# A change to a kernel

A Trainium2 kernel in raw Bass. Each change is traced through the code before it is run; then its result is given, and at the end why.

## The inputs

From the reference program:

~~~python
kernel_name = 'mk_metaformer_d1_conv_nhwc512_r4_fe1062'
_drawn_inputs = setup_inputs
def setup_inputs(seed: int=0):
    np.random.seed(seed)
    _w = jnp.asarray
    def _rec_inputs():
        import jax
        import jax.numpy as jnp
        _gk = jax.random.key(seed)
        x = -0.000125 + 0.9999 * jax.random.normal(jax.random.fold_in(_gk, 1), (16, 16, 16, 128), jnp.float32)
        return x
    x = _rec_inputs()
    def _L0_conv_setup():
        import jax, jax.numpy as jnp
        import numpy as np
        B, H, W, C = (16, 16, 16, 128)
        DIM, VDIM = (64, 64)
        key = jax.random.key(seed)
        ks = jax.random.split(key, 5)
        s = 0.02
        return {'x': jax.random.normal(ks[0], (B, H, W, C), jnp.float32), 'Wq': jax.random.normal(ks[1], (C, DIM), jnp.float32) * s, 'bq': jnp.zeros((DIM,), jnp.float32), 'Wk': jax.random.normal(ks[2], (C, VDIM), jnp.float32) * s, 'bk': jnp.zeros((VDIM,), jnp.float32), 'Wv': jax.random.normal(ks[3], (C, VDIM), jnp.float32) * s, 'bv': jnp.zeros((VDIM,), jnp.float32), 'Wr': jax.random.normal(ks[4], (DIM, C), jnp.float32) * s, 'br': jnp.zeros((C,), jnp.float32)}
    _L0_conv_all = _L0_conv_setup()
    _L0_conv_in = {k: v for k, v in _L0_conv_all.items() if k in ('Wq', 'bq', 'Wk', 'bk', 'Wv', 'bv', 'Wr', 'br')}
    del _L0_conv_all
    def _L0_ffn_setup():
        import jax, jax.numpy as jnp
        import numpy as np
        NUM_EXPERTS = 8
        TOP_K = 2
        key = jax.random.key(seed)
        ks = jax.random.split(key, 6)
        B, S, D, F, E = (2, 512, 128, 384, NUM_EXPERTS)
        scale = 0.02
        return {'x': jax.random.normal(ks[0], (B, S, D), dtype=jnp.float32), 'Wg': jax.random.normal(ks[1], (D, E), dtype=jnp.float32) * scale, 'W1': jax.random.normal(ks[2], (E, D, F), dtype=jnp.float32) * scale, 'W2': jax.random.normal(ks[3], (E, F, D), dtype=jnp.float32) * scale, 'W3': jax.random.normal(ks[4], (E, D, F), dtype=jnp.float32) * scale, 'b3': jax.random.normal(ks[5], (E, F), dtype=jnp.float32) * scale}
    _L0_ffn_all = _L0_ffn_setup()
    _L0_ffn_in = {k: v for k, v in _L0_ffn_all.items() if k in ('Wg', 'W1', 'W2', 'W3', 'b3')}
    del _L0_ffn_all
    return {'x': x, 'L0_conv_Wq': _L0_conv_in['Wq'], 'L0_conv_bq': _L0_conv_in['bq'], 'L0_conv_Wk': _L0_conv_in['Wk'], 'L0_conv_bk': _L0_conv_in['bk'], 'L0_conv_Wv': _L0_conv_in['Wv'], 'L0_conv_bv': _L0_conv_in['bv'], 'L0_conv_Wr': _L0_conv_in['Wr'], 'L0_conv_br': _L0_conv_in['br'], 'L0_ffn_Wg': _L0_ffn_in['Wg'], 'L0_ffn_W1': _L0_ffn_in['W1'], 'L0_ffn_W2': _L0_ffn_in['W2'], 'L0_ffn_W3': _L0_ffn_in['W3'], 'L0_ffn_b3': _L0_ffn_in['b3']}
def setup_inputs(seed=0):
    import zlib
    import numpy as np
    out = dict(_drawn_inputs(seed))
    spreads = {'L0_conv_bq': (0.0, 0.8),
     'L0_conv_bk': (0.0, 0.8),
     'L0_conv_bv': (0.0, 0.8),
     'L0_conv_br': (0.0, 0.1)}
    factors = {'L0_conv_Wq': 8.0,
     'L0_conv_Wk': 8.0,
     'L0_conv_Wv': 8.0,
     'L0_conv_Wr': 8.0,
     'L0_ffn_Wg': 8.0,
     'L0_ffn_W1': 7.884,
     'L0_ffn_W2': 7.832,
     'L0_ffn_W3': 7.863,
     'L0_ffn_b3': 8.0}
    for name, (base, spread) in spreads.items():
        noise = np.random.default_rng([zlib.crc32(name.encode()), seed]).standard_normal(out[name].shape)
        drawn = base * np.exp(spread * noise) if base else spread * noise
        out[name] = jnp.asarray(drawn.astype(out[name].dtype))
    for name, factor in factors.items():
        out[name] = (out[name] * factor).astype(out[name].dtype)
    return out
~~~

## The kernel

This version passes the check below. Parts that the changes do not touch are left out, as marked.

~~~python
from contextlib import ExitStack
import concourse.bass as bass
from concourse import mybir
F32 = mybir.dt.float32
F32R = mybir.dt.float32r
BF16 = mybir.dt.bfloat16
I32 = mybir.dt.int32
U32 = mybir.dt.uint32
ALU = mybir.AluOpType
ACT = mybir.ActivationFunctionType
AX = mybir.AxisListType
P = 128
LN_C_EPS = 1e-6
LN_T_EPS = 1e-5
def ds(start, size):
    return slice(start, start + size) if isinstance(start, int) else bass.ds(start, size)
class Step:
    def __init__(self, pair, offset):
        self.pair, self.offset = pair, offset
        self.par = offset % 2
        self.half = pair + offset // 2
        self.n = pair * 2 + offset
    def shift(self, k):
        return Step(self.pair, self.offset + k)
class Slot:
# ... lines 26 to 28 left out
        self.par = offset % 2
        self.ring = offset % ring
        self.round = rnd + offset // ring
    def shift(self, k):
        return Slot(self.rnd, self.offset + k, self.size, self.tiles)
    def has(self, k):
        return not isinstance(self.n, int) or 0 <= self.n + k < self.tiles
def build(nc, x, Wq, bq, Wk, bk, Wv, bv, Wr, br, Wg, W1, W2, W3, b3, out):
    B, H, W, C = x.shape
    TOK = B * H * W
    NT = TOK // P
    DIM = Wq.shape[1]
    VDIM = Wk.shape[1]
    E, _, F = W1.shape
    TPU = 4
    NU = NT // TPU
# ... lines 45 to 50 stand in the diff
    LOADED_FIRST = 3
    EARLY = 3
    ROW = P + 2
# ... lines 54 to 58 left out
    assert IMG == 2 * P and C == P and 2 * DIM == P and 2 * VDIM == P and NU % 2 == 0
# ... lines 60 to 63 left out
    result_rows = nc.dram_tensor("result_rows", [K * TOK + (E + SPARE) * P, P], F32)
    with ExitStack() as ctx:
        def sb(name, shape, dt=F32):
            return ctx.enter_context(nc.sbuf_tensor(name, shape, dt))
        def sem(name):
            return ctx.enter_context(nc.semaphore(name))
        bank = [ctx.enter_context(nc.psum_tensor(f"bank{i}", [P, 512], F32)) for i in range(8)]
        ident = sb("ident", [P, P])
        earlier = sb("earlier", [P, P], BF16)
# ... lines 73 to 80 left out
        eps = sb("eps", [P, 2, TPU])
        pad_rows = sb("pad_rows", [P, E + SPARE, ROW])
        wkv = sb("wkv", [P, P])
# ... lines 84 to 101 stand in the diff
        b3_all = sb("b3_all", [P, E, F])
        x_all = sb("x_all", [P, NT, C])
        x1_all = x_all
        stats = sb("stats", [P, 2, TPU, 6])
        mean_var = sb("mean_var", [P, 2, TPU, 2])
        var_eps = sb("var_eps", [P, 2, TPU])
# ... lines 108 to 110 left out
        rstd = sb("rstd", [P, 2, TPU])
        shift = sb("shift", [P, 2, TPU])
        xn = [sb(f"xn{i}", [P, TPU, C]) for i in range(2)]
        xn_t = sb("xn_t", [P, TPU * P])
# ... lines 115 to 117 left out
        exp_sum = sb("exp_sum", [P, 2])
        inv_sum = sb("inv_sum", [P, 2])
# ... lines 120 to 128 stand in the diff
        chosen = sb("chosen", [P, K, TPU, E])
        member = sb("member", [P, TPU, E], BF16)
# ... lines 131 to 136 stand in the diff
        place = sb("place", [P, TPU, E])
        place_of = sb("place_of", [P, K * TPU, E])
# ... lines 139 to 158 left out
        ring_upi = sb("ring_upi", [1, RING], I32)
        before_last = sb("before_last", [1, RING], I32)
# ... lines 161 to 166 stand in the diff
        act_hi = [sb(f"act_hi{i}", [P, F], F32R) for i in range(2)]
        act_lo = [sb(f"act_lo{i}", [P, F], F32R) for i in range(2)]
        w_flat = w_all[:].rearrange("p e j f -> p (e j f)")
        UC = TPU * C
        both = w_flat[:, 0:NU * K * UC]
        ys = [w_flat[:, NU * K * UC + i * P:NU * K * UC + (i + 1) * P] for i in range(RESULTS)]
        assert NU * K * UC + RESULTS * P <= E * 3 * F
# ... lines 174 to 179 left out
        small_in = sem("small_in")
# ... lines 181 to 189 left out
        wqr_ps = sem("wqr_ps")
        wqr_sb = sem("wqr_sb")
# ... lines 192 to 194 left out
        shift_ready = sem("shift_ready")
# ... lines 196 to 203 left out
        kv_ps = sem("kv_ps")
# ... lines 205 to 211 left out
        mix_ps = sem("mix_ps")
        mix_sb = sem("mix_sb")
# ... lines 214 to 222 stand in the diff
        rank_ps = sem("rank_ps")
        rows_ready = sem("rows_ready")
# ... lines 225 to 237 left out
        waited_dve = sem("waited_dve")
# ... lines 239 to 267 left out
        RANK = TPU * E
# ... lines 269 to 273 left out
        def at_least(eng, semaphore, value):
            if not (isinstance(value, int) and value <= 0):
                eng.wait_ge(semaphore, value)
        def wait_in_front(eng, own, *waits):
            for semaphore, value in waits:
                eng.wait_ge(semaphore, value)
            eng.sem_inc(own, 1)
        def exists(u):
            return 0 <= u.n < NU
# ... lines 283 to 294 left out
        def run_slots(eng, head, tail, before, load=None):
# ... lines 296 to 313 left out
        def pad_region(eng, e):
            n_rows = eng.value_load(count_i[0:1, e:e + 1], min_val=0, max_val=TOK)
            eng.dma_start(sorted_rows[ds(n_rows + e * REGION, P), :], pad_rows[:, e, :]).then_inc(pads_in, 16)
# ... lines 317 to 325 left out
        def _(sp):
            def load_x(u):
                at_least(sp, x_in[u.par], u.half * 16)
                sp.dma_start(x_all[:, ds(u.n * TPU, TPU), :].rearrange("p (b s) c -> p b (s c)", s=2),
                             x_tok[:, ds(u.n * 2, 2), :]).then_inc(x_in[u.par], 16)
            load_x(Step(0, 0))
            for dst, src in ((wkv[:, 0:VDIM], Wk), (wkv[:, VDIM:P], Wv),
                             (bkv[0:VDIM, :], bk.unsqueeze(1)), (bkv[VDIM:P, :], bv.unsqueeze(1))):
                sp.dma_start(dst, src).then_inc(kv_in, 16)
# ... lines 335 to 346 left out
            sp.dma_start(b3_all[:].rearrange("p e f -> p (e f)"),
                         b3.rearrange("e f -> (e f)").partition_broadcast(P)).then_inc(b3_in, 16)
# ... lines 349 to 352 left out
            def free_rows(u):
                sp.wait_ge(scattered[u.par], u.half * (16 * SCATTERS) + 16 * SCATTERS)
# ... lines 355 to 363 left out
            def load_rows(q, b):
# ... lines 365 to 367 left out
                if isinstance(s, int) and s == 0:
                    sp.wait_ge(pads_in, 16 * (E + SPARE))
                    sp.wait_ge(scattered[0], 16 * SCATTERS * (NU // 2))
# ... lines 371 to 375 left out
                sp.dma_start(xs[b][:], sorted_rows[ds(first, P), :]).then_inc(xs_in[b], 16)
# ... lines 377 to 383 left out
            def load_results(u, k):
                at_least(sp, y_in[u.ring][k], u.round * 16)
                src = result_rows[ds(u.n * TPU * P + k * TOK, TPU * P), :]
                sp.dma_start(both[:, ds((u.n * K + k) * UC, UC)].rearrange("p (b m) -> p b m", b=2),
                             src.rearrange("(b p s) c -> p b (s c)", p=P, s=2)).then_inc(y_in[u.ring][k], 16)
# ... lines 389 to 403 left out
        def _(pe):
            def transpose_wq():
                pe.wait_ge(proj_in, 16 * 3)
# ... lines 407 to 415 stand in the diff
                for t in range(TPU):
                    last = nc.tensor.transpose(bank[0][:, t * P:(t + 1) * P], xn[u.par][:, t, :], ident[:])
                last.then_inc(xnt_ps, 1)
            def project_kv(u):
                pe.wait_ge(xnt_sb, u.n + 1)
                at_least(pe, exp_done, u.n)
                nc.tensor.matmul(bank[1][:], wkv[:], xn_t[:], start=True, stop=True).then_inc(kv_ps, 1)
            def transpose_probs(u):
                wait_in_front(pe, waited_pe, (probs_ready, u.n + 1), *([(pk_sb, u.n)] if exists(u.shift(-1)) else []))
# ... lines 425 to 429 left out
            def weigh_tokens(u):
                pe.wait_ge(pk_sb, u.n + 1)
                at_least(pe, mix_sb, u.n)
                for m in range(2):
                    for s in range(2):
                        last = nc.tensor.matmul(bank[3][:, m * VDIM:(m + 1) * VDIM], xn[u.par][:, 2 * m + s, :],
                                                pk[:, 2 * m + s, :], start=(s == 0), stop=(s == 1))
                last.then_inc(xk_ps, 1)
            def mix_channels(u):
# ... lines 439 to 478 stand in the diff
                                 seen[:].unsqueeze(1).broadcast_to([P, TPU, E]), start=False, stop=False)
                for t in range(TPU - 1):
                    rest = TPU - 1 - t
                    last = nc.tensor.matmul(o[:, (t + 1) * E:TPU * E].rearrange("p (t e) -> p t e", e=E), all_ones[:],
                                            member[:, t:t + 1, :].broadcast_to([P, rest, E]),
                                            start=False, stop=(rest == 1))
                last.then_inc(rank_ps, 1)
            def keep_busy(n, o=bank[7]):
                for _ in range(n):
# ... lines 488 to 519 stand in the diff
            keep_busy(10)
            pe.wait_ge(pool_consts, POOL_CONSTS)
            pe.wait_ge(kv_in, 16 * 4)
            run_units(iteration)
            pe.wait_ge(rows_ready, NU)
# ... lines 525 to 529 left out
            def transpose_rows(s):
                at_least(pe, xs_lo_ready, s.n)
                pe.wait_ge(xs_in[s.ring], 16 * s.round + 16)
                nc.tensor.transpose(bank[0][:, 0:P], xs[s.ring][:, 0:P], ident[:]).then_inc(xst_ps, 1)
            def up(s, e):
                if not s.has(1):
                    pe.wait_ge(xs_lo_ready, s.n + 1)
                for j in range(2):
# ... lines 538 to 541 left out
                    nc.tensor.matmul(o, xs_hi[s.par][:], w[1], start=False, stop=True).then_inc((h_ps, g_ps)[j], 1)
# ... lines 543 to 561 left out
            def head(s):
                if s.has(1):
                    transpose_rows(s.shift(1))
                if s.has(0):
                    up(s, experts[s.offset])
            def tail(s):
                if s.has(-1):
                    transpose_act(s.shift(-1))
                if s.has(-2):
                    down(s.shift(-2), experts[s.offset - 2])
            run_slots(pe, head, tail, transpose_rows,
# ... lines 573 to 581 stand in the diff
                act.wait_ge(wq_t_ps, 1)
# ... lines 583 to 592 stand in the diff
            def normalise_x(u):
                act.wait_ge(shift_ready, u.n + 1)
                at_least(act, xk_ps, u.n - 1)
                for t in range(TPU):
                    last = nc.scalar.activation(xn[u.par][:, t, :],
                                                x_all[:, ds(u.n * TPU + t, 1), :].rearrange("p a c -> p (a c)"),
                                                ACT.Identity, bias=shift[:, 0, t:t + 1], scale=rstd[:, 0, t:t + 1])
# ... lines 600 to 606 stand in the diff
                at_least(act, probs_ready, u.n)
                for m in range(2):
                    last = nc.scalar.activation(exps[:, m, :], bank[1][:, m * IMG:(m + 1) * IMG], ACT.Exp,
                                                bias=exp_bias[:, m:m + 1], accum_out=exp_sum[:, m:m + 1])
                last.then_inc(exp_done, 1)
            def normalise_probs(u):
                act.wait_ge(inv_ready, u.n + 1)
                at_least(act, attn_ps, u.n - 1)
# ... lines 615 to 618 left out
            def copy_pk(u):
                act.wait_ge(pk_ps, u.n + 1)
                at_least(act, xk_ps, u.n)
                nc.scalar.activation(pk[:], bank[2][:, 0:TPU * VDIM].rearrange("p (t v) -> p t v", t=TPU),
                                     ACT.Copy).then_inc(pk_sb, 1)
            def copy_xk(u):
                act.wait_ge(xk_ps, u.n + 1)
                at_least(act, mix_ps, u.n)
                nc.scalar.activation(xk[:], bank[3][:, 0:P], ACT.Copy).then_inc(xk_sb, 1)
            def normalise_t(u):
                act.wait_ge(shift_ready, u.n + 4)
                act.wait_ge(rows_free, u.n + 1)
                for t in range(TPU):
                    last = nc.scalar.activation(
                        row_buf[u.par][:, t, :, 0:C],
# ... lines 634 to 643 stand in the diff
                                     w_all[:, ds(u.n, 1), 0:2, :].rearrange("p a j f -> p (a j) f"),
                                     ACT.Copy).then_inc(w_hi_ready, 1)
                nc.scalar.activation(w_down[:, ds(u.n, 1), :, 0, :].rearrange("p a k c -> p (a k) c"),
                                     w_all[:, ds(u.n, 1), 2, :].rearrange("p a (k c) -> p (a k) c", k=KF),
                                     ACT.Copy).then_inc(w_hi_ready, 1)
            def rough_rstd(m):
                act.wait_ge(var_ready, m.n + 1)
                at_least(act, shift_ready, m.n)
                nc.scalar.activation(log_var[:], var_eps[:], ACT.Ln).then_inc(log_steps, 1)
                act.wait_ge(log_steps, m.n + 1)
# ... lines 654 to 660 stand in the diff
                    rough_rstd(later)
                if exists(i):
# ... lines 663 to 670 stand in the diff
                if exists(old):
                    normalise_t(old)
                if exists(later):
# ... lines 674 to 687 stand in the diff
            act.wait_ge(count_ready, 1)
            for e in range(1, E, 2):
                pad_region(act, e)
            act.wait_ge(rows_ready, NU)
            nc.scalar.activation(warm[:], gap_exp[0:1, 0:1], ACT.Silu)
            def copy_rows_t(s):
                act.wait_ge(xst_ps, s.n + 1)
                at_least(act, g_ps, s.n - 1)
                at_least(act, xs_lo_ready, s.n - 1)
                nc.scalar.activation(xs_hi[s.par][:], bank[0][:, 0:P], ACT.Copy).then_inc(xs_hi_ready, 1)
            def silu(s):
                act.wait_ge(h_ps, s.n + 1)
                at_least(act, act_ready, s.n - 1)
                nc.scalar.activation(silu_h[s.par][:], bank[1 + s.par][:, 0:F], ACT.Silu).then_inc(silu_ready, 1)
            def copy_act_t(s):
                act.wait_ge(actt_ps, s.n + 1)
                at_least(act, y_ps, s.n - 1)
                nc.scalar.activation(act_hi[s.par][:], bank[5 + s.par][:, 0:F], ACT.Copy).then_inc(act_hi_ready, 1)
            def scale_result(s):
                act.wait_ge(y_ps, s.n + 1)
                at_least(act, y_sum, s.n - 1)
                nc.scalar.activation(y_parts[s.par][:].rearrange("p a c -> p (a c)"),
                                     bank[7][:, 0:2 * C], ACT.Copy,
                                     scale=xs[s.ring][:, WEIGHT:WEIGHT + 1]).then_inc(y_sb, 1)
# ... lines 712 to 722 left out
            def store(u):
                act.wait_ge(res_ready, u.n + 1)
                act.dma_start(out_tok[:, ds(u.n * 2, 2), :],
                              both[:, ds((u.n * K + 1) * UC, UC)].rearrange("p (b m) -> p b m", b=2)
                              ).then_inc(out_done, 16)
            with act.Fori(0, NU // 2) as q:
                store(Step(q, 0))
                store(Step(q, 1))
            act.wait_ge(out_done, 16 * NU)
        @block.vector
        def _(dve):
            nc.vector.memset(eps[:, 0], LN_C_EPS)
# ... lines 735 to 740 stand in the diff
            nc.vector.tensor_copy(region[:], region_i[:])
            nc.vector.tensor_copy(ring_up[:], ring_upi[:])
            nc.vector.tensor_copy(iota_s[:], iota_si[:]).then_inc(dve_consts, 1)
            def after(ins, semaphore, value):
                ins.then_inc(semaphore, 1)
                dve.wait_ge(semaphore, value)
            def stats_of_x(u):
                wait_in_front(dve, waited_dve, (x_in[u.par], u.half * 16 + 16))
# ... lines 749 to 752 left out
                wait_in_front(dve, waited_dve, (bn_c_steps, u.n * 2 + 1), *mean_var_read(u.n))
# ... lines 754 to 756 left out
            def stats_of_x1(u):
                wait_in_front(dve, waited_dve, (x1_ready, u.n + 1))
# ... lines 759 to 762 left out
                wait_in_front(dve, waited_dve, (bn_t_steps, u.n * 2 + 1), *mean_var_read(u.n + 3))
# ... lines 764 to 766 left out
            def add_eps(m):
# ... lines 768 to 770 left out
                at_least(dve, bn_t_steps, (m.n - 2) * 2)
                nc.vector.tensor_tensor(var_eps[:], mean_var[:, :, :, 1], eps[:], ALU.add).then_inc(var_ready, 1)
            def find_shift(m):
                dve.wait_ge(rough_ready, m.n + 1)
                after(nc.vector.scalar_tensor_tensor(out=newton[0][:], in0=var_eps[:], scalar=-0.5, in1=rough[:],
                                                     op0=ALU.mult, op1=ALU.mult), newton_steps, m.n * 3 + 1)
                after(nc.vector.tensor_tensor(newton[1][:], newton[0][:], rough[:], ALU.mult),
                      newton_steps, m.n * 3 + 2)
# ... lines 779 to 784 stand in the diff
                dve.wait_ge(br_hi_ready, 1)
                nc.vector.tensor_tensor(br_lo[:], br_row[:], br_hi[:].bitcast(F32), ALU.subtract)
                after(nc.vector.tensor_scalar(br_first[:], br_hi[:].bitcast(F32), ident[0:2, 0:1], None, ALU.mult),
                      br_steps, 1)
                nc.vector.scalar_tensor_tensor(out=br_parts[:], in0=br_lo[:].bitcast(F32), scalar=ident[0:2, 1:2],
                                               in1=br_first[:], op0=ALU.mult, op1=ALU.add).then_inc(br_ready, 1)
            def add_mix_bias(u):
# ... lines 792 to 799 stand in the diff
                after(nc.vector.tensor_reduce(neg_max[:], bank[1][:].rearrange("p (m n) -> p m n", m=2), AX.X,
                                              ALU.max, negate=True), max_steps, u.n + 1)
                nc.vector.tensor_scalar(exp_bias[:], neg_max[:], bkv[:, 0:1], bkv[:, 0:1],
                                        ALU.subtract, ALU.add).then_inc(kv_bias, 1)
            def invert_sums(u):
                dve.wait_ge(exp_done, u.n + 1)
                at_least(dve, probs_ready, u.n)
# ... lines 807 to 824 stand in the diff
                    chosen[:], iota_e[:].unsqueeze(1).unsqueeze(1).broadcast_to([P, K, TPU, E]),
                    top_idx[:, :, 0:K].rearrange("p t k -> p k t").unsqueeze(3).broadcast_to([P, K, TPU, E]),
                    ALU.is_equal), pick_steps, u.n * 3 + 3)
                nc.vector.tensor_tensor(member[:], chosen[:, 0], chosen[:, 1], ALU.add).then_inc(member_ready, 1)
            def split_weights(u):
                done = (u.n - EARLY) * 2
                dve.wait_ge(w_hi_ready, done + 1)
                nc.vector.tensor_tensor(w_up[:, ds(u.n, 1), :, 1, :].rearrange("p a j f -> p (a j) f"),
                                        w_all[:, ds(u.n, 1), 0:2, :].rearrange("p a j f -> p (a j) f"),
# ... lines 834 to 836 left out
                nc.vector.tensor_tensor(w_down[:, ds(u.n, 1), :, 1, :].rearrange("p a k c -> p (a k) c"),
                                        w_all[:, ds(u.n, 1), 2, :].rearrange("p a (k c) -> p (a k) c", k=KF),
                                        w_down[:].bitcast(F32)[:, ds(u.n, 1), :, 0, :].rearrange("p a k c -> p (a k) c"),
                                        ALU.subtract).then_inc(w_lo_ready, 1)
            def weigh_and_place(u):
                rows_i = row_buf[u.par][:].bitcast(I32)
                dve.wait_ge(rows_free, u.n + 1)
                dve.wait_ge(gap_exp_ready, u.n + 1)
                after(nc.vector.tensor_scalar(gap_den[:], gap_exp[:], 1.0, None, ALU.add), weight_steps, u.n * 2 + 1)
                after(nc.vector.reciprocal(row_buf[u.par][:, :, 0, WEIGHT], gap_den[:]), weight_steps, u.n * 2 + 2)
                nc.vector.tensor_tensor(row_buf[u.par][:, :, 1, WEIGHT], gap_exp[:], row_buf[u.par][:, :, 0, WEIGHT],
                                        ALU.mult)
                for k, way in ((0, TOK), (1, -TOK)):
                    nc.vector.scalar_tensor_tensor(
# ... lines 851 to 857 stand in the diff
                                              place[:].unsqueeze(1).broadcast_to([P, K, TPU, E]), ALU.mult),
                      place_steps, u.n * 3 + 2)
                with nc.allow_low_precision("whole numbers below 2^24, and sums of up to four ones"):
                    nc.vector.tensor_reduce(position[u.par][:], place_of[:], AX.X, ALU.add)
                    after(nc.vector.tensor_reduce(member_sum[:], member[:].rearrange("p t e -> p e t"), AX.X, ALU.add),
# ... lines 863 to 877 stand in the diff
                    add_mix_bias(i)
                if exists(new):
# ... lines 880 to 886 stand in the diff
                if exists(i):
# ... lines 888 to 896 stand in the diff
            chain = [0]
            def link(ins):
                chain[0] += 1
                after(ins, table_steps, chain[0])
            dve.wait_ge(counts_ps, 2)
            nc.vector.tensor_copy(count_i[:], bank[7][0:1, 0:E]).then_inc(count_ready, 1)
            nc.vector.tensor_copy(filled_up[:], bank[7][0:1, E:E + 1].broadcast_to([1, RING]))
            link(nc.vector.tensor_scalar(count_up[:], bank[7][0:1, 0:E], float(P - 1), None, ALU.add))
# ... lines 905 to 926 left out
            nc.vector.scalar_tensor_tensor(out=slot_row[:], in0=slot_in[:], scalar=float(P), in1=slot_base[:],
                                           op0=ALU.mult, op1=ALU.add).then_inc(table_ready, 1)
# ... lines 929 to 931 left out
            nc.vector.tensor_scalar(first_half[:], ring_tiles[:], 1.0, 16.0, ALU.max, ALU.mult).then_inc(half_table, 1)
            dve.wait_ge(table_ready, 1)
            dve.wait_ge(b3_in, 16)
            def add_b3(s, e):
                dve.wait_ge(g_ps, s.n + 1)
                nc.vector.tensor_tensor(gate[s.par][:], bank[3 + s.par][:, 0:F],
                                        b3_all[:, ds(e, 1), :].rearrange("p a f -> p (a f)"),
                                        ALU.add).then_inc(gate_ready, 1)
            def gated(s):
# ... lines 941 to 943 left out
                nc.vector.tensor_tensor(act_rows[s.par][:], silu_h[s.par][:], gate[s.par][:],
                                        ALU.mult).then_inc(act_ready, 1)
            def split_rows(s):
                dve.wait_ge(xs_hi_ready, s.n + 1)
                at_least(dve, g_ps, s.n - 1)
                nc.vector.tensor_tensor(xs_lo[s.par][:], bank[0][:, 0:P], xs_hi[s.par][:].bitcast(F32),
                                        ALU.subtract).then_inc(xs_lo_ready, 1)
            def split_act(s):
                dve.wait_ge(act_hi_ready, s.n + 1)
                at_least(dve, y_ps, s.n - 1)
                nc.vector.tensor_tensor(act_lo[s.par][:], bank[5 + s.par][:, 0:F], act_hi[s.par][:].bitcast(F32),
                                        ALU.subtract).then_inc(act_lo_ready, 1)
# ... lines 956 to 967 left out
            def add_half(u, k, done):
# ... lines 969 to 971 left out
                if k == 1:
                    dve.wait_ge(half_ready, NU)
                nc.vector.tensor_tensor(y if k == 1 else x1, x1, y, ALU.add).then_inc(done, 1)
# ... lines 975 to 979 left out
        def _(pool):
# ... lines 981 to 996 left out
            def scatter_rows(u):
                wait_in_front(pool, waited_pool, (tn_ready, u.n + 1), (rows_ready, u.n + 1))
                for k in range(K):
                    for t in range(TPU):
                        c = k * TPU + t
                        nc.gpsimd.indirect_dma_start(
                            out=sorted_rows.ap(),
# ... lines 1004 to 1011 stand in the diff
                nc.gpsimd.tensor_copy(w_down[:, e, :, 0, :],
                                      w_all[:, e, 2, :].rearrange("p (k c) -> p k c", k=KF)).then_inc(early_hi_ready, 1)
            def split_early(e):
                pool.wait_ge(early_hi_ready, e + 1)
                nc.gpsimd.tensor_tensor(w_up[:, e, :, 1, :], w_all[:, e, 0:2, :],
                                        w_up[:].bitcast(F32)[:, e, :, 0, :], ALU.subtract)
                nc.gpsimd.tensor_tensor(w_down[:, e, :, 1, :],
                                        w_all[:, e, 2, :].rearrange("p (k c) -> p k c", k=KF),
                                        w_down[:].bitcast(F32)[:, e, :, 0, :], ALU.subtract).then_inc(early_lo_ready, 1)
# ... lines 1021 to 1026 left out
            def sum_result(s):
# ... lines 1028 to 1031 left out
                nc.gpsimd.tensor_tensor(ys[s.ring % RESULTS][:], y_parts[s.par][:, 0, :], y_parts[s.par][:, 1, :],
                                        ALU.add).then_inc(y_sum, 1)
# ... lines 1034 to 1068 left out
~~~

## The check

Each version is built for the chip and then run in the instruction-level simulator with its race detector on. The run must end, and the outputs must be finite and agree with the reference within bounds. A version can fail by a data race, a semaphore race, a deadlock, NaN or inf, wrong values, a read of memory that it has not written, or a refusal by the build. The simulator fills memory that was never written with NaN and refuses most reads of bytes that still belong to an earlier tile.

## Change 1, to the kernel above

~~~diff
--- before.py
+++ after.py
@@ -45,6 +45,7 @@
     IMG = H * W
     K = 2
     KF = F // P
+    CE = C + E
     REGION = TOK + P
     NS = (K * TOK + E * (P - 1)) // P
     SPARE = NS - K * TOK // P
@@ -84,18 +85,19 @@
         bkv = sb("bkv", [P, 1])
         wq = sb("wq", [P, DIM])
         bq_col = sb("bq_col", [DIM, 1])
-        wr = sb("wr", [DIM, C])
-        br_row = sb("br_row", [2, C])
-        br_hi = sb("br_hi", [2, C], F32R)
-        br_lo = sb("br_lo", [2, C], F32R)
-        br_first = sb("br_first", [2, C])
-        br_parts = sb("br_parts", [2, C], F32R)
+        wr = sb("wr", [DIM, CE])
+        br_row = sb("br_row", [2, CE])
+        br_hi = sb("br_hi", [2, CE], F32R)
+        br_lo = sb("br_lo", [2, CE], F32R)
+        br_first = sb("br_first", [2, CE])
+        br_parts = sb("br_parts", [2, CE], F32R)
         ones_row = sb("ones_row", [2, P], F32R)
         wq_t = sb("wq_t", [DIM, C])
-        wqr = sb("wqr", [P, C])
+        wqr = sb("wqr", [P, CE])
         bq_wide = sb("bq_wide", [DIM, P])
-        bqr = sb("bqr", [P, C])
+        bqr = sb("bqr", [P, CE])
         wg = sb("wg", [P, E])
+        wg_mid = sb("wg_mid", [P, E])
         w_all = sb("w_all", [P, E, 3, F])
         w_up = sb("w_up", [P, E, 2, 2, F], F32R)
         w_down = sb("w_down", [P, E, KF, 2, C], F32R)
@@ -120,9 +122,11 @@
         probs = [sb(f"probs{i}", [P, 2, IMG]) for i in range(2)]
         pk = sb("pk", [P, TPU, VDIM])
         xk = sb("xk", [P, 2 * VDIM])
-        mix = sb("mix", [P, 2 * C])
+        mix = sb("mix", [P, 2 * CE])
         row_buf = [sb(f"row_buf{i}", [P, TPU, K, ROW]) for i in range(2)]
-        tn_t = sb("tn_t", [P, TPU * P])
+        std_x = [sb(f"std_x{i}", [P, TPU]) for i in range(2)]
+        x_logits = [sb(f"x_logits{i}", [P, TPU, E]) for i in range(2)]
+        logits = sb("logits", [P, TPU, E])
         top = sb("top", [P, TPU, 8])
         top_idx = sb("top_idx", [P, TPU, 8], U32)
         swapped = sb("swapped", [P, TPU])
@@ -131,6 +135,7 @@
         member_sum = sb("member_sum", [P, E], BF16)
         seen = sb("seen", [P, E], BF16)
         gap = sb("gap", [P, TPU])
+        gap_scaled = sb("gap_scaled", [P, TPU])
         gap_exp = sb("gap_exp", [P, TPU])
         gap_den = sb("gap_den", [P, TPU])
         warm = sb("warm", [1, 1])
@@ -161,6 +166,7 @@
         ring_tiles = sb("ring_tiles", [1, RING], I32)
         first_half = sb("first_half", [1, RING], I32)
         xs = [sb(f"xs{i}", [P, ROW]) for i in range(RING)]
+        mean_of, wr_t, br_wide, br_col = xs[0][:, 0:P], xs[1][:, 0:DIM], xs[2][:, 0:P], xs[3][:, 0:1]
         xs_hi = [sb(f"xs_hi{i}", [P, P], F32R) for i in range(2)]
         xs_lo = [sb(f"xs_lo{i}", [P, P], F32R) for i in range(2)]
         act_rows = [sb(f"act_rows{i}", [P, F]) for i in range(2)]
@@ -214,9 +220,16 @@
         attn_ps = sem("attn_ps")
         x1_ready = sem("x1_ready")
         tn_ready = sem("tn_ready")
-        tnt_ps = sem("tnt_ps")
-        tnt_sb = sem("tnt_sb")
-        logits_ps = sem("logits_ps")
+        wg_mean_ps = sem("wg_mean_ps")
+        wg_mid_ready = sem("wg_mid_ready")
+        wr_t_ps = sem("wr_t_ps")
+        wr_t_sb = sem("wr_t_sb")
+        wr_logits_ps = sem("wr_logits_ps")
+        wr_logits_sb = sem("wr_logits_sb")
+        br_wide_ready = sem("br_wide_ready")
+        x_logits_ps = sem("x_logits_ps")
+        x_logits_sb = sem("x_logits_sb")
+        logits_steps = sem("logits_steps")
         member_ready = sem("member_ready")
         gap_ready = sem("gap_ready")
         gap_exp_ready = sem("gap_exp_ready")
@@ -407,9 +420,23 @@
                 nc.tensor.transpose(bank[4][0:DIM, 0:P], wq[:], ident[:]).then_inc(wq_t_ps, 1)
             def weights_product():
                 pe.wait_ge(wq_t_sb, 1)
-                nc.tensor.matmul(bank[5][:, 0:C], wq_t[:], wr[:], start=True, stop=True).then_inc(wqr_ps, 1)
+                pe.wait_ge(wr_logits_sb, 2)
+                nc.tensor.matmul(bank[5][:, 0:CE], wq_t[:], wr[:], start=True, stop=True).then_inc(wqr_ps, 1)
                 pe.wait_ge(bq_wide_ready, 1)
-                nc.tensor.matmul(bank[5][:, C:2 * C], bq_wide[:], wr[:], start=True, stop=True).then_inc(wqr_ps, 1)
+                nc.tensor.matmul(bank[5][:, CE:2 * CE], bq_wide[:], wr[:], start=True, stop=True).then_inc(wqr_ps, 1)
+            def transpose_wr():
+                nc.tensor.transpose(bank[5][0:C, 0:DIM], wr[:, 0:C], ident[0:DIM, 0:DIM]).then_inc(wr_t_ps, 1)
+            def mean_of_wg():
+                pe.wait_ge(small_in, 16 * 3)
+                nc.tensor.matmul(bank[6][:, 0:E], mean_of, wg[:], start=True, stop=True).then_inc(wg_mean_ps, 1)
+            def logits_of_weights():
+                pe.wait_ge(wg_mid_ready, 1)
+                pe.wait_ge(wr_t_sb, 1)
+                nc.tensor.matmul(bank[5][0:DIM, 2 * CE:2 * CE + E], wr_t, wg_mid[:],
+                                 start=True, stop=True).then_inc(wr_logits_ps, 1)
+                pe.wait_ge(br_wide_ready, 1)
+                nc.tensor.matmul(bank[5][:, 2 * CE + E:2 * CE + 2 * E], br_wide, wg_mid[:],
+                                 start=True, stop=True).then_inc(wr_logits_ps, 1)
             def transpose_xn(u):
                 pe.wait_ge(xn_ready, u.n + 1)
                 at_least(pe, xnt_sb, u.n)
@@ -439,40 +466,34 @@
                 pe.wait_ge(xk_sb, u.n + 1)
                 at_least(pe, wqr_sb, 2)
                 for m in range(2):
-                    last = nc.tensor.matmul(bank[3][VDIM:P, P + m * C:P + (m + 1) * C],
+                    last = nc.tensor.matmul(bank[3][VDIM:P, P + m * CE:P + (m + 1) * CE],
                                             xk[:, m * VDIM:(m + 1) * VDIM], wqr[:], start=True, stop=True)
                 last.then_inc(mix_ps, 1)
             def spread_br(u):
                 at_least(pe, x1_ready, u.n)
                 pe.wait_ge(br_ready, 1)
-                nc.tensor.matmul(bank[4][:].rearrange("p (t c) -> p t c", t=TPU), ones_row[:],
-                                 br_parts[:].unsqueeze(1).broadcast_to([2, TPU, C]), start=True, stop=False)
+                for m in range(2):
+                    nc.tensor.matmul(bank[4 + m][:, 0:2 * CE].rearrange("p (s c) -> p s c", s=2), ones_row[:],
+                                     br_parts[:].unsqueeze(1).broadcast_to([2, 2, CE]), start=True, stop=False)
             def attend(u):
                 pe.wait_ge(mix_sb, u.n + 1)
                 for t in range(TPU):
                     m, s = t // 2, t % 2
-                    o = bank[4][:, t * C:(t + 1) * C]
+                    o = bank[4 + m][:, s * CE:(s + 1) * CE]
                     last = nc.tensor.matmul(o, probs[u.par][VDIM:P, m, s * P:(s + 1) * P],
-                                            mix[VDIM:P, m * C:(m + 1) * C], start=False, stop=(t == TPU - 1))
+                                            mix[VDIM:P, m * CE:(m + 1) * CE], start=False, stop=(s == 1))
                 last.then_inc(attn_ps, 1)
-            def transpose_tn(u):
-                pe.wait_ge(tn_ready, u.n + 1)
-                at_least(pe, tnt_sb, u.n)
+            def logits_of_x(u):
+                at_least(pe, x_logits_sb, u.n)
                 for t in range(TPU):
-                    last = nc.tensor.transpose(bank[5][:, t * P:(t + 1) * P], row_buf[u.par][:, t, 0, 0:C], ident[:])
-                last.then_inc(tnt_ps, 1)
-            def route(u):
-                pe.wait_ge(tnt_sb, u.n + 1)
-                at_least(pe, rows_ready, u.n)
-                for t in range(TPU):
-                    last = nc.tensor.matmul(bank[6][:, t * E:(t + 1) * E], tn_t[:, t * P:(t + 1) * P], wg[:],
+                    last = nc.tensor.matmul(bank[6][:, t * E:(t + 1) * E], xn_t[:, t * P:(t + 1) * P], wg_mid[:],
                                             start=True, stop=True)
-                last.then_inc(logits_ps, 1)
+                last.then_inc(x_logits_ps, 1)
             def count_rows(o, done):
                 nc.tensor.matmul(o, all_ones[:], seen[:], start=True, stop=True).then_inc(done, 1)
             def rank(u):
                 pe.wait_ge(member_ready, u.n + 1)
-                o = bank[6][:, RANK:RANK + TPU * E]
+                o = bank[7][:, RANK:RANK + TPU * E]
                 nc.tensor.matmul(o, earlier[:], member[:].rearrange("p t e -> p (t e)"),
                                  start=True, stop=False)
                 nc.tensor.matmul(o.rearrange("p (t e) -> p t e", e=E), all_ones[:],
@@ -488,32 +509,33 @@
                     nc.tensor.matmul(o[:].rearrange("p (a b) -> p a b", a=4), all_ones[:],
                                      all_ones[:].unsqueeze(1).broadcast_to([P, 4, P]), start=True, stop=True)
             def iteration(i):
-                later, new, old, rated = i.shift(2), i.shift(1), i.shift(-1), i.shift(-2)
+                later, new, old = i.shift(2), i.shift(1), i.shift(-1)
                 if exists(i):
                     transpose_probs(i)
                     spread_br(i)
-                if exists(rated):
-                    if rated.n == NU - 1:
+                if exists(old):
+                    if old.n == NU - 1:
                         pe.wait_ge(rows_ready, NU - 1)
                         count_rows(bank[7][:, E:2 * E], counts_ps)
-                    rank(rated)
+                    rank(old)
                 if exists(i):
                     weigh_tokens(i)
                     mix_channels(i)
                 if exists(new):
                     project_kv(new)
+                    logits_of_x(new)
                 if exists(i):
                     attend(i)
-                if exists(old):
-                    transpose_tn(old)
                 if i.n == -2:
                     transpose_wq()
+                    transpose_wr()
+                    mean_of_wg()
                 if exists(later):
                     transpose_xn(later)
                 if i.n == -2:
+                    logits_of_weights()
+                if i.n == -1:
                     weights_product()
-                if exists(old):
-                    route(old)
                 if i.n in (-1, 0):
                     keep_busy(8)
             pe.wait_ge(dve_consts, 2)
@@ -573,9 +595,9 @@
                       lambda s: load_experts(s, experts, mybir.EngineType.PE))
         @block.scalar
         def _(act):
-            for dst, src in ((wq[:], Wq), (wr[:], Wr), (bq_col[:], bq.unsqueeze(1))):
+            for dst, src in ((wq[:], Wq), (wr[:, 0:C], Wr), (bq_col[:], bq.unsqueeze(1))):
                 act.dma_start(dst, src).then_inc(proj_in, 16)
-            for dst, src in ((br_row[:], br.partition_broadcast(2)), (wg[:], Wg)):
+            for dst, src in ((wg[:], Wg), (br_col, br.unsqueeze(1)), (br_row[:, 0:C], br.partition_broadcast(2))):
                 act.dma_start(dst, src).then_inc(small_in, 16)
             nc.scalar.preload_act_table_set("natural_log_exp_and_others")
             def copy_wq():
@@ -583,10 +605,19 @@
                 nc.scalar.activation(wq_t[:], bank[4][0:DIM, 0:P], ACT.Copy).then_inc(wq_t_sb, 1)
             def copy_products():
                 act.wait_ge(wqr_ps, 2)
-                nc.scalar.activation(wqr[:], bank[5][:, 0:C], ACT.Copy).then_inc(wqr_sb, 1)
-                nc.scalar.activation(bqr[:], bank[5][:, C:2 * C], ACT.Copy).then_inc(wqr_sb, 1)
+                nc.scalar.activation(wqr[:], bank[5][:, 0:CE], ACT.Copy).then_inc(wqr_sb, 1)
+                nc.scalar.activation(bqr[:], bank[5][:, CE:2 * CE], ACT.Copy).then_inc(wqr_sb, 1)
+            def copy_wr_t():
+                act.wait_ge(wr_t_ps, 1)
+                nc.scalar.activation(wr_t, bank[5][0:C, 0:DIM], ACT.Copy).then_inc(wr_t_sb, 1)
+            def copy_logits_of_weights():
+                act.wait_ge(wr_logits_ps, 2)
+                nc.scalar.activation(wr[:, C:CE], bank[5][0:DIM, 2 * CE:2 * CE + E], ACT.Copy).then_inc(wr_logits_sb, 1)
+                nc.scalar.activation(br_row[:, C:CE], bank[5][0:2, 2 * CE + E:2 * CE + 2 * E],
+                                     ACT.Copy).then_inc(wr_logits_sb, 1)
             def round_br():
-                act.wait_ge(small_in, 16 * 2)
+                act.wait_ge(small_in, 16 * 3)
+                act.wait_ge(wr_logits_sb, 2)
                 act.wait_ge(dve_consts, 2)
                 nc.scalar.activation(ones_row[:], all_ones[0:2, :], ACT.Copy)
                 nc.scalar.activation(br_hi[:], br_row[:], ACT.Copy).then_inc(br_hi_ready, 1)
@@ -600,7 +631,7 @@
                 last.then_inc(xn_ready, 1)
             def copy_xnt(u):
                 act.wait_ge(xnt_ps, u.n + 1)
-                at_least(act, kv_ps, u.n)
+                at_least(act, x_logits_ps, u.n)
                 nc.scalar.activation(xn_t[:], bank[0][:], ACT.Copy).then_inc(xnt_sb, 1)
             def exp_kv(u):
                 act.wait_ge(kv_bias, u.n + 1)
@@ -634,10 +665,6 @@
                         x1_all[:, ds(u.n * TPU + t, 1), :].broadcast_to([P, K, C]),
                         ACT.Identity, bias=shift[:, 1, t:t + 1], scale=rstd[:, 1, t:t + 1])
                 last.then_inc(tn_ready, 1)
-            def copy_tnt(u):
-                act.wait_ge(tnt_ps, u.n + 1)
-                at_least(act, logits_ps, u.n)
-                nc.scalar.activation(tn_t[:], bank[5][:], ACT.Copy).then_inc(tnt_sb, 1)
             def round_weights(u):
                 act.wait_ge(late_in, EXPERT_LOADS)
                 nc.scalar.activation(w_up[:, ds(u.n, 1), :, 0, :].rearrange("p a j f -> p (a j) f"),
@@ -654,7 +681,7 @@
                 nc.scalar.activation(rough[:], log_var[:], ACT.Exp, scale=-0.5).then_inc(rough_ready, 1)
             def exp_gap(u):
                 act.wait_ge(gap_ready, u.n + 1)
-                nc.scalar.activation(gap_exp[:], gap[:], ACT.Exp).then_inc(gap_exp_ready, 1)
+                nc.scalar.activation(gap_exp[:], gap_scaled[:], ACT.Exp).then_inc(gap_exp_ready, 1)
             def iteration(i):
                 later, new, old = i.shift(2), i.shift(1), i.shift(-1)
                 if has_norms(later):
@@ -663,8 +690,10 @@
                     copy_pk(i)
                 if exists(new):
                     copy_xnt(new)
+                if exists(old):
+                    exp_gap(old)
                 if i.n == -1:
-                    copy_products()
+                    copy_logits_of_weights()
                     round_br()
                 if exists(i):
                     copy_xk(i)
@@ -674,14 +703,12 @@
                     normalise_x(later)
                 if i.n == -2:
                     copy_wq()
+                    copy_wr_t()
                 if exists(new):
                     exp_kv(new)
-                if exists(old):
-                    copy_tnt(old)
-                if exists(new):
                     normalise_probs(new)
-                if exists(old):
-                    exp_gap(old)
+                if i.n == -1:
+                    copy_products()
                 if 0 <= i.n < E - EARLY:
                     round_weights(i.shift(EARLY))
             run_units(iteration)
@@ -735,6 +762,7 @@
             nc.vector.memset(eps[:, 1], LN_T_EPS)
             nc.vector.memset(mean_var[:], 0.0)
             nc.vector.memset(seen[:], 0.0)
+            nc.vector.memset(mean_of, 1.0 / C)
             nc.vector.memset(all_ones[:], 1.0).then_inc(dve_consts, 1)
             dve.wait_ge(pool_consts, POOL_CONSTS)
             nc.vector.tensor_copy(iota_e[:], iota_ei[:])
@@ -779,6 +807,7 @@
                 wait_norms(dve, m)
                 after(nc.vector.scalar_tensor_tensor(out=rstd[:], in0=newton[1][:], scalar=1.5, in1=rough[:],
                                                      op0=ALU.add, op1=ALU.mult), newton_steps, m.n * 3 + 3)
+                nc.vector.tensor_tensor(std_x[m.par][:], var_eps[:, 0], rstd[:, 0], ALU.mult)
                 nc.vector.scalar_tensor_tensor(out=shift[:], in0=mean_var[:, :, :, 0], scalar=-1.0, in1=rstd[:],
                                                op0=ALU.mult, op1=ALU.mult).then_inc(shift_ready, 1)
             def split_br():
@@ -792,8 +821,8 @@
                 dve.wait_ge(mix_ps, u.n + 1)
                 at_least(dve, attn_ps, u.n)
                 nc.vector.tensor_tensor(mix[VDIM:P, :].rearrange("p (m c) -> p m c", m=2),
-                                        bank[3][VDIM:P, P:P + 2 * C].rearrange("p (m c) -> p m c", m=2),
-                                        bqr[VDIM:P, :].unsqueeze(1).broadcast_to([VDIM, 2, C]),
+                                        bank[3][VDIM:P, P:P + 2 * CE].rearrange("p (m c) -> p m c", m=2),
+                                        bqr[VDIM:P, :].unsqueeze(1).broadcast_to([VDIM, 2, CE]),
                                         ALU.add).then_inc(mix_sb, 1)
             def max_kv(u):
                 dve.wait_ge(kv_ps, u.n + 1)
@@ -807,18 +836,42 @@
                 nc.vector.reciprocal(inv_sum[:], exp_sum[:]).then_inc(inv_ready, 1)
             def add_x(u):
                 dve.wait_ge(attn_ps, u.n + 1)
-                nc.vector.tensor_tensor(x1_all[:, ds(u.n * TPU, TPU), :],
-                                        bank[4][:].rearrange("p (t c) -> p t c", t=TPU),
-                                        x1_all[:, ds(u.n * TPU, TPU), :], ALU.add).then_inc(x1_ready, 1)
+                for m in range(2):
+                    x = x1_all[:, ds(u.n * TPU + 2 * m, 2), :]
+                    last = nc.vector.tensor_tensor(
+                        x, bank[4 + m][:, 0:2 * CE].rearrange("p (s c) -> p s c", s=2)[:, :, 0:C], x, ALU.add)
+                last.then_inc(x1_ready, 1)
+            def scale_x_logits(u):
+                dve.wait_ge(x_logits_ps, u.n + 1)
+                nc.vector.tensor_tensor(x_logits[u.par][:],
+                                        bank[6][:, 0:TPU * E].rearrange("p (t e) -> p t e", e=E),
+                                        std_x[u.par][:].unsqueeze(2).broadcast_to([P, TPU, E]),
+                                        ALU.mult).then_inc(x_logits_sb, 1)
+            def add_logits(u):
+                dve.wait_ge(attn_ps, u.n + 1)
+                dve.wait_ge(x_logits_sb, u.n + 1)
+                for m in range(2):
+                    last = nc.vector.tensor_tensor(
+                        logits[:, 2 * m:2 * m + 2, :],
+                        bank[4 + m][:, 0:2 * CE].rearrange("p (s c) -> p s c", s=2)[:, :, C:CE],
+                        x_logits[u.par][:, 2 * m:2 * m + 2, :], ALU.add)
+                after(last, logits_steps, u.n + 1)
             def choose_pair(u):
-                wait_in_front(dve, waited_dve, (logits_ps, u.n + 1))
                 for t in range(TPU):
-                    last = nc.vector.max(top[:, t, :], bank[6][:, t * E:(t + 1) * E])
+                    last = nc.vector.max(top[:, t, :], logits[:, t, :])
                 after(last, pick_steps, u.n * 3 + 1)
-                nc.vector.tensor_tensor(gap[:], top[:, :, 1], top[:, :, 0], ALU.subtract).then_inc(gap_ready, 1)
+                nc.vector.tensor_tensor(gap[:], top[:, :, 1], top[:, :, 0], ALU.subtract)
+            def scale_gap(u):
+                dve.wait_ge(shift_ready, u.n + 4)
+                nc.vector.tensor_tensor(gap_scaled[:], gap[:], rstd[:, 1], ALU.mult).then_inc(gap_ready, 1)
+            def centre_wg():
+                dve.wait_ge(small_in, 16 * 3)
+                nc.vector.tensor_copy(br_wide, br_col.broadcast_to([C, P])).then_inc(br_wide_ready, 1)
+                dve.wait_ge(wg_mean_ps, 1)
+                nc.vector.tensor_tensor(wg_mid[:], wg[:], bank[6][:, 0:E], ALU.subtract).then_inc(wg_mid_ready, 1)
             def choose_experts(u):
                 for t in range(TPU):
-                    last = nc.vector.max_index(top_idx[:, t, :], top[:, t, :], bank[6][:, t * E:(t + 1) * E])
+                    last = nc.vector.max_index(top_idx[:, t, :], top[:, t, :], logits[:, t, :])
                 after(last, pick_steps, u.n * 3 + 2)
                 nc.vector.tensor_tensor(swapped[:], top_idx[:, :, 0], top_idx[:, :, 1], ALU.is_gt)
                 after(nc.vector.tensor_tensor(
@@ -851,7 +904,7 @@
                         out=rows_i[:, :, k, DEST], in0=swapped[:], scalar=float(way),
                         in1=dest_ids[:, ds(u.n * TPU, TPU), k], op0=ALU.mult, op1=ALU.add)
                 dve.wait_ge(rank_ps, u.n + 1)
-                after(nc.vector.tensor_tensor(place[:], bank[6][:, RANK:RANK + TPU * E].rearrange("p (t e) -> p t e", e=E),
+                after(nc.vector.tensor_tensor(place[:], bank[7][:, RANK:RANK + TPU * E].rearrange("p (t e) -> p t e", e=E),
                                               region[:].unsqueeze(1).broadcast_to([P, TPU, E]), ALU.add),
                       place_steps, u.n * 3 + 1)
                 after(nc.vector.tensor_tensor(place_of[:].rearrange("p (k t) e -> p k t e", k=K), chosen[:],
@@ -863,15 +916,17 @@
                           place_steps, u.n * 3 + 3)
                 nc.vector.tensor_tensor(seen[:], seen[:], member_sum[:], ALU.add).then_inc(rows_ready, 1)
             def iteration(i):
-                later, new, old, rated = i.shift(2), i.shift(1), i.shift(-1), i.shift(-2)
-                if exists(rated):
-                    weigh_and_place(rated)
+                later, new, old = i.shift(2), i.shift(1), i.shift(-1)
                 if has_norms(later):
                     find_shift(later)
+                if exists(old):
+                    scale_gap(old)
+                    weigh_and_place(old)
                 if i.n == -2:
                     dve.wait_ge(proj_in, 16 * 3)
                     nc.vector.tensor_copy(bq_wide[:], bq_col[:].broadcast_to([DIM, P])).then_inc(bq_wide_ready, 1)
                     dve.wait_ge(kv_in, 16 * 4)
+                    centre_wg()
                 if exists(i.shift(3)):
                     stats_of_x(i.shift(3))
                 if exists(i):
@@ -880,7 +935,12 @@
                     max_kv(new)
                 if i.n == -1:
                     split_br()
+                if exists(new):
+                    scale_x_logits(new)
                 if exists(i):
+                    add_logits(i)
+                    choose_pair(i)
+                    choose_experts(i)
                     add_x(i)
                 if exists(new):
                     invert_sums(new)
@@ -888,9 +948,6 @@
                     stats_of_x1(i)
                 if has_norms(i.shift(3)):
                     add_eps(i.shift(3))
-                if exists(old):
-                    choose_pair(old)
-                    choose_experts(old)
                 if 0 < i.n <= E - EARLY:
                     split_weights(i.shift(EARLY - 1))
             run_units(iteration)
@@ -1004,8 +1061,8 @@
                             out_offset=bass.IndirectOffsetOnAxis(ap=position[u.par][:, c:c + 1], axis=0),
                             in_=row_buf[u.par][:, t, k, :], in_offset=None).then_inc(scattered[u.par], 16)
             def iteration(i):
-                if exists(i.shift(-2)):
-                    scatter_rows(i.shift(-2))
+                if exists(i.shift(-1)):
+                    scatter_rows(i.shift(-1))
             pool.wait_ge(dve_consts, 1)
             def round_early(e):
                 nc.gpsimd.tensor_copy(w_up[:, e, :, 0, :], w_all[:, e, 0:2, :])
~~~

### Trace

1. Hunks in order.
- `CE = C + E` is 136. `wr`, `br_*`, `wqr`, `bqr` and `mix` widen to CE, and `wg_mid` is new.
- `tn_t` goes; `std_x`, `x_logits`, `logits` and `gap_scaled` come. `mean_of`, `wr_t`, `br_wide` and `br_col` alias `xs[0..3]`.
- Semaphores `tnt_*` and `logits_ps` go; ten others come.
- PE: set-up matmuls in banks 5 and 6; `mix_channels` widens in bank 3; `spread_br` and `attend` use banks 4 and 5; `logits_of_x` uses bank 6; `rank` moves to bank 7; `rated` becomes `old`.
- ScalarE: `small_in` counts 3 DMAs; set-up copies are added; `copy_products` moves to the end of iteration -1; `copy_tnt` goes; `exp_gap` moves up.
- VectorE: `mean_of` memset, `std_x`, `scale_x_logits`, `add_logits`, `scale_gap`, `centre_wg`; placement runs one iteration earlier.
- Pool: scatter runs one iteration earlier.

2. Sizes: TOK = 4096, NT = 32, NU = 8. Bank 3 ends at column 128 + 272 = 400. Bank 5 set-up ends at 272 + 16 = 288. Each of banks 4 and 5 carries 272 columns in `spread_br`. All are below 512 fp32, so no matmul leaves its bank. `wr[:, 0:C]` is [64, 128], its transpose is [128, 64], and `wr_t` is 64 columns of a 130-column `xs`. Shapes agree.

3. Are the aliased bytes written before they are read? `nc.vector.memset(mean_of, 1.0 / C)` stands ahead of the `all_ones` memset that increments `dve_consts`, and PE does `pe.wait_ge(dve_consts, 2)`. `br_col` is a DMA counted in `small_in`, and `centre_wg` waits for all 48. `br_wide` has `br_wide_ready`, and `wr_t` has `wr_t_sb`. `wr[:, C:CE]` and `br_row[:, C:CE]` come from `copy_logits_of_weights`; `weights_product` and `round_br` both wait `wr_logits_sb` for 2. All new names have a writer with a wait.

4. Does iteration -2 deadlock? PE issues `transpose_wq`, `transpose_wr` and `mean_of_wg`, which need only DMAs, then `transpose_xn(0)`, which needs `normalise_x(0)`. VectorE does `find_shift(0)` and then `centre_wg`, which waits `wg_mean_ps`, already queued on PE ahead of `logits_of_weights`. ScalarE does `normalise_x(0)`, `copy_wq` and `copy_wr_t`. `logits_of_weights` then gets `wg_mid_ready`, `wr_t_sb` and `br_wide_ready`. No cycle. Bank 6 columns 0:8, read by `centre_wg`, are overwritten by `logits_of_x(0)` only after PE has waited `wg_mid_ready`.

5. Steady state, i = 3. VectorE: `find_shift(5)`, `scale_gap(2)`, then `weigh_and_place(2)`, which needs `rank_ps` 3. PE reaches `rank(2)` after `transpose_probs(3)` (`probs_ready` 4, produced in ScalarE's iteration 2) and `spread_br(3)` (`x1_ready` 3, produced in VectorE's iteration 2). ScalarE's `exp_gap(2)` follows `copy_pk(3)` and `copy_xnt(4)`; the latter needs `x_logits_ps` 4, incremented by `logits_of_x(3)` in PE's iteration 2. Nothing waits on itself. At i = 8, `old.n` = 7 and `count_rows` waits `rows_ready` 7, which `weigh_and_place(6)` gave at i = 7.

6. Numerics. `std_x = var_eps * rstd` is the standard deviation, so `xn · wg_mid * std` equals `x · wg_mid`, since each column of `wg_mid` sums to zero. The attention part passes through `wr @ wg_mid`. Ranking is unaffected by a positive per-token scale, and the gap is multiplied by `rstd[:, 1]`. `find_shift(u + 3)` supplies that for unit u, and `shift_ready` u + 4 matches. `std_x[par]`: `find_shift(i + 2)` overwrites the parity of unit i, whose `scale_x_logits` ran in iteration i - 1. Values look right.

7. Bank 7 for `rank`: `rank(u)` waits `member_ready` u + 1, and that increment comes on VectorE after `weigh_and_place(u - 1)` read the old ranks. `keep_busy` also writes bank 7, on PE's own queue, with its last trip at i = 0, before `rank(0)` at i = 1. The last count uses columns 8:16, ranks use 32:64, and a `start=True` elsewhere in the bank clears bits, not data. Closed.

8. Banks 4 and 5 between units: `spread_br(u)` waits `x1_ready` u. `add_logits(u - 1)` comes before `add_x(u - 1)` on VectorE and is waited for by `after(last, logits_steps, ...)`. That covers u ≥ 1.

9. For u = 0, what orders `spread_br(0)` after the earlier user of bank 5? The earlier user is `weights_product` in PE iteration -1, writing `bank[5][:, 0:CE]` and `bank[5][:, CE:2 * CE]`. The reader is ScalarE's `copy_products`, now the last call of iteration -1:
`normalise_probs(new)` / `if i.n == -1: copy_products()`.
PE at iteration 0 runs `transpose_probs(0)`, which waits `probs_ready` 1 (the `pk_sb` wait is dropped since unit -1 does not exist). Then `spread_br(0)`: `at_least(pe, x1_ready, 0)` emits nothing, and `pe.wait_ge(br_ready, 1)`. Then it writes `bank[4 + m][:, 0:2 * CE]`, with m = 1 being bank 5, columns 0:272, exactly what `copy_products` reads.

10. Does either wait imply that the copies finished? `br_ready` comes from `split_br`, which waits `br_hi_ready` from `round_br`, earlier in ScalarE's iteration -1 than `copy_products`. `probs_ready` belongs to `normalise_probs(0)`; its increment is in left-out lines, but that call stands in front of `copy_products`. Both signals therefore predate the two reads. The semaphore that would tell is `wqr_sb`, and PE waits on it only in `mix_channels`: `at_least(pe, wqr_sb, 2)`, which stands after `spread_br(0)` in PE's order. The rest of `transpose_probs` is left out; its printed waits name only `probs_ready` and `pk_sb`.

11. Was this closed earlier? `spread_br` used bank 4 alone, and bank 5 was next written by `transpose_tn`, behind `tn_ready`, which ScalarE raises after `copy_products`. That write was ordered after the copies. Now the PE write and the ScalarE read of the same bank and bytes start from the same event, the end of `normalise_probs(0)`. PE needs a few short matmuls before bank 5; ScalarE has two PSUM copies to do. The Trainium skill's PSUM page says the hardware does not arbitrate between two engines on one bank and quadrant, and that colliding reads return wrong data. An overwrite before the copy would also spoil `wqr` or `bqr`.

12. Remaining places. `copy_xnt` waiting `x_logits_ps` covers both readers of `xn_t`, since `logits_of_x` follows `project_kv`. `mix` is overwritten behind `attn_ps`. `gap_scaled` is rewritten after `gap_exp_ready` of the previous unit. No further fault.

13. Weighing: no deadlock, illegal operand or unwritten read shows in the printed lines. The unordered pair is ScalarE's `copy_products` read of bank 5 against PE's `spread_br(0)` write, with no semaphore path on any schedule, so the race detector should report it early in the run. The forecast is a data race.

Verdict before the run: it fails with a data race (chance of passing: 8 in 100).

### Result

The version failed with a data race.

~~~text
PsumBankConflict: PSUM bank conflict (core 0): PE WRITE(bank5) and the earlier Activation READ(bank5) both use PSUM bank 5, partitions 0-31, and nothing orders them: the earlier instruction is Activation instruction #31 and engine PE is only synchronized with Activation instructions through #29.
Prior Instruction I-4303 : ACT Activation out=[dt.float32@bqr_set:[[136, 128], [1, 136]]] in=[dt.float32@bank5_set+136:[[512, 128], [1, 136]], 0, 1, 0] func=ActivationFunctionType.Copy  update:S[wqr_sb]++1
Current Instruction I-1226 :  PE Matmult out=[dt.float32@bank5_set:[[512, 128], [1, 272]]] in=[dt.float32r@br_parts_set:[[136, 2], [0, 2], [1, 136]], dt.float32r@ones_row_set:[[128, 2], [1, 128]]] start_tensor_calc=True stop_tensor_calc=False tile_size=(32, 128) tile_position=(0, 0) 
~~~

## Trying a fix

Steps 9 to 11 found it: Activation #31 is the `bqr` copy in `copy_products`, reading `bank5` from column 136, and the PE Matmult is `spread_br(0)` with m = 1, writing columns 0:272. PE has synchronized only through #29, so `spread_br` needs `wqr_sb` at 2.

~~~diff
--- before.py
+++ after.py
@@ -471,4 +471,5 @@
                 last.then_inc(mix_ps, 1)
             def spread_br(u):
+                at_least(pe, wqr_sb, 2)
                 at_least(pe, x1_ready, u.n)
                 pe.wait_ge(br_ready, 1)
~~~

The count of 2 comes only after both product copies, so the bank 5 write of `spread_br(0)` follows their reads. `copy_products` waits for `wqr_ps` 2 from PE's iteration -1 and for nothing after `spread_br(0)`, so no cycle appears. Later units find the count reached. Banks 6 and 7 look ordered through `wg_mid_ready` and `member_ready`. The remaining risk is a second fault in left-out row-buffer lines or in the values, which the early stop hid. Chance of passing: 87 in 100.

The patched version passed the check.

The pass confirms that `wqr_sb` at 2 puts the first bank 5 write behind both product copies and that the added wait closes no cycle; the patched version was not run on a chip. This is a cure. It gives up the overlap of ScalarE's two copies with the first `spread_br`, its bank 4 part included, which has no need of the wait. The same wait in `mix_channels` is now redundant.

## Why change 1 failed

The deciding rule is in the message and on the Trainium skill's PSUM page: two engines on one bank and quadrant need ordering. In the first kernel `copy_products` also preceded `round_br`, so `br_ready` itself followed from the copies, and `spread_br` stayed in bank 4. A chip would be exposed too: a collision gives wrong reads and an error, and an early overwrite spoils `wqr` or `bqr` (not run).

The trace in hindsight. Steps 9 to 11 decided it, naming the exact pair and the missing `wqr_sb` wait. Step 7 is false in "the last count uses columns 8:16": the count into those columns is taken at `old.n == NU - 1` behind `rows_ready` 7, while `count_i` reads the totals from columns 0:8, likely written by a later count in left-out lines. Its conclusion about the ranks stands. Step 10 rested on left-out lines for the `probs_ready` increment and the rest of `transpose_probs`; the message's limit of #29 settles that PE was not synchronized with either copy. The patched version bears out steps 4 and 5 on deadlock and step 6 on values, in the simulator, since it adds one wait and leaves those lines as they were.

To carry over. When a change gives a PSUM bank a new first writer or moves the copy that empties it later on its engine, check at the first trip, where `at_least` emits no wait, that some wait of the writer follows from that copy.
